# A change to a kernel

A Trainium2 kernel in Tile. Each change is traced through the code before it is run; then its result is given, and at the end why.

## The inputs

The reference program's inputs, by name, type and shape:

~~~text
x: float32 [16, 256, 256]
ctx_1024: float32 [16, 120, 256]
L0_attn_W_KQV: float32 [768, 256]
L0_attn_W_O: float32 [256, 256]
L0_xattn_Wq: float32 [256, 256]
L0_xattn_bq: float32 [256]
L0_xattn_Wk: float32 [256, 256]
L0_xattn_bk: float32 [256]
L0_xattn_Wv: float32 [256, 256]
L0_xattn_bv: float32 [256]
L0_xattn_Wo: float32 [256, 256]
L0_xattn_bo: float32 [256]
L0_ffn_Wq: float32 [256, 512]
L0_ffn_bq: float32 [512]
L0_ffn_K1: float32 [64, 32]
L0_ffn_K2: float32 [64, 32]
L0_ffn_W_up: float32 [16384, 256]
L0_ffn_W_down: float32 [16384, 256]
L1_attn_ocr_context: float32 [4, 512, 256]
L1_attn_Wq: float32 [256, 256]
L1_attn_bq: float32 [256]
L1_attn_Wk: float32 [256, 256]
L1_attn_bk: float32 [256]
L1_attn_Wv: float32 [256, 256]
L1_attn_bv: float32 [256]
L1_attn_Wo: float32 [256, 256]
L1_attn_bo: float32 [256]
L1_attn_ocr_bias: float32 [256]
L1_xattn_w_cq: float32 [256]
L1_xattn_b_cq: float32 []
L1_xattn_w_c: float32 [256]
L1_xattn_b_c: float32 []
L1_xattn_w_q: float32 [256]
L1_xattn_b_q: float32 []
L1_xattn_W_l: float32 [256, 1024]
L1_xattn_b_l: float32 [256]
L1_ffn_W1: float32 [8, 256, 1024]
L1_ffn_b1: float32 [8, 1024]
L1_ffn_W2: float32 [8, 1024, 256]
L1_ffn_b2: float32 [8, 256]
L1_ffn_Wr: float32 [256, 8]
L1_ffn_br: float32 [8]
~~~

## The kernel

This version passes the check below. Parts that the changes do not touch are left out, as marked.

~~~python
import math
from contextlib import ExitStack
from collections import deque
from itertools import zip_longest
import concourse.bass as bass
import concourse.tile as tile
from concourse import mybir
from concourse._compat import with_exitstack
from concourse.masks import make_identity
F32 = mybir.dt.float32
U32 = mybir.dt.uint32
AF = mybir.ActivationFunctionType
ALU = mybir.AluOpType
AX = mybir.AxisListType
PSUM = bass.MemoryType.PSUM
P = 128
D = 256
S = 256
NH = 16
DH = 16
HG, HR = 4, 32
NQ = 120
EPS = 1e-5
NEG = -1.0e30
LOWEST = -3.0e38
PH, PK, PT = 8, 64, 10
PS = 13
HS = PH * PS
NHI, NLO = 128, 32
NE, FF = 8, 1024
R_W, R_FIRST, R_TOKEN, RW = 256, 258, 259, 260
WX = 2 * FF + FF // P + FF // P * D
C_XBQ, C_XBK, C_PBQ, C_ABQ, C_OCR, C_ABK, C_XBV, C_ABV, C_WCQ, C_WC, C_WQ = 0, 4, 8, 12, 16, 20, 24, 26, 28, 30, 32
N_COLV = C_WQ + 2
R_XBO, R_ABO, R_BL, R_BR, R_SC = 0, 256, 512, 768, 776
N_ROWV = R_SC + 3
@with_exitstack
def tile_decoder(ctx: ExitStack, tc: tile.TileContext, a: dict, out: bass.AP):
    nc = tc.nc
    B = a["x"].shape[0]
    NT = 2 * B
    CAP = B * S
    serial = [0]
    def T(pool, shape, tag, dt=F32, bufs=None):
        serial[0] += 1
        return pool.tile(shape, dt, tag=tag, name=f"{tag}_{serial[0]}", bufs=bufs)
    def pool(stack, name, bufs=1, space=None):
        kw = {} if space is None else {"space": space}
        return stack.enter_context(tc.tile_pool(name=name, bufs=bufs, **kw))
# ... lines 50 to 62 left out
    def col(c, n=1):
        return colv[:, c : c + n]
    def row(c, n):
        return rowv[:, c - R_BR : c - R_BR + n]
    def long_row(pool_, c):
        t = T(pool_, [1, D], "long_row")
        nc.scalar.dma_start(t, a["rowv"][:, c : c + D])
        return t
    xt = []
    def moments(wk, mean_var, x):
        st = T(wk, [P, 6], "bnst")
        nc.vector.bn_stats(st, x)
        nc.vector.bn_aggr(mean_var, st)
    def normalized(wk, b):
        xn = T(wk, [P, 2, D], "xn")
        for t in range(2):
            i = 2 * b + t
            nc.vector.tensor_scalar(
                xn[:, t, :], xt[b][:, t, :], mv[:, i, 0:1], rstd[:, i : i + 1], ALU.subtract, ALU.mult
            )
        return xn
    def fresh(wk, b, group=4):
        if b % group == 0:
            ts = range(2 * b, 2 * (b + group))
            for i in ts:
                moments(wk, mv[:, i, :], xt[i // 2][:, i % 2, :])
            std = T(wk, [P, 2 * group], "std")
            nc.scalar.activation(std, mv[:, ts.start : ts.stop, 1], AF.Sqrt, bias=eps)
            nc.vector.reciprocal(rstd[:, ts.start : ts.stop], std)
        return normalized(wk, b)
    def transposed(ps, xn, dst):
        pt = T(ps, [P, 2, 2, P], "t1")
        for dc in range(2):
            for t in range(2):
                nc.tensor.transpose(pt[:, dc, t, :], xn[:, t, dc * P : (dc + 1) * P], ident)
        nc.scalar.copy(dst, pt.rearrange("p c t n -> p c (t n)"))
    def project(o, w, c0, n, rhs, stop=True):
        for dc in range(2):
            nc.tensor.matmul(o, lhsT=w[:, dc, c0 : c0 + n], rhs=rhs[:, dc, :], start=dc == 0, stop=stop and dc == 1)
    def project_rows(o, xT, tok, w, c0, n, bias=None):
        nr = o.shape[0]
        if bias is not None:
            nc.tensor.matmul(o, lhsT=ones[:, 0:nr], rhs=bias, start=True, stop=False)
        for dc in range(2):
            nc.tensor.matmul(
                o, lhsT=xT[:, dc, tok], rhs=w[:, dc, c0 : c0 + n], start=bias is None and dc == 0, stop=dc == 1
            )
# ... lines 110 to 115 left out
                def others_go(k):
                    while k and others:
                        g = others.popleft()
                        if next(g, 0) is None:
                            others.append(g)
                            k -= 1
# ... lines 122 to 139 left out
    class Attention:
        def __init__(self, pools, prepare, ready, kts, causal=None, qbias=None, w=None, badd=None, then=None):
            self.wk, self.ps, self.psa, self.psb = pools
            self.prepare_, self.ready_, self.kts, self.causal, self.then = prepare, ready, kts, causal, then
            self.qbias, self.w, self.badd = qbias, w, badd
            self.c = {}
        def stages(self):
            return [self.prepare, self.ready, self.maxima, self.weigh, self.values, self.finish]
        def prepare(self, b):
            c = self.c[b] = {}
            yield from self.prepare_(b, c)
            nc.gpsimd.memset(c["q"][:, :, :, DH : DH + 1], 0.0)
            if self.badd is not None:
                nc.gpsimd.tensor_tensor(xt[b], xt[b], self.badd.unsqueeze(1).to_broadcast([P, 2, D]), ALU.add)
        def ready(self, b):
            c = self.c[b]
            yield from self.ready_(b, c)
            if "kT" not in c:
                c["kT"] = T(self.wk, [P, HG, S], "kT", bufs=3)
                yield from self.turned(c["kT"], c["k"])
            c["qT"] = T(self.wk, [P, HG, S], "qT", bufs=2)
            yield from self.turned(c["qT"], c["q"], self.qbias)
# ... lines 162 to 179 left out
        def scores(self, sc, lhs, ls, rhs, rs, g0, ng, rp):
            def one(r, g):
                rows_ = slice(HR * (rp + r), HR * (rp + r + 1))
                nc.tensor.matmul(
                    sc[0 : ls.stop - ls.start, r, g, 0 : rs.stop - rs.start],
                    lhsT=lhs[rows_, g0 + g, ls],
                    rhs=rhs[rows_, g0 + g, rs],
                    start=True,
                    stop=True,
                )
            return [lambda r=r, g=g: one(r, g) for g in range(ng) for r in range(2)]
# ... lines 191 to 241 left out
                            def after(sc=sc, pT=pT, kt=kt, kn=kn, ng=ng):
                                nc.scalar.activation(pT[0:kn], sc[0:kn], AF.Exp, scale=1.0 / math.sqrt(DH))
                                if self.causal is not None:
                                    own = pT[:, :, :, 0:P]
                                    nc.gpsimd.affine_select(
                                        own, own, pattern=[[0, 2], [0, ng], [1, P]], compare_op=ALU.is_ge, fill=0.0,
                                        base=0, channel_multiplier=-1,
                                    )
# ... lines 250 to 285 left out
        def finish(self, b):
# ... lines 287 to 303 left out
            del self.c[b]
    def ringed(pool_, shape, tag, n, value):
        ring = []
        for i in range(n):
            t = T(pool_, shape, f"{tag}{i}")
            nc.gpsimd.memset(t, value)
            ring.append(t)
        return ring
    def folded(st_pool, tmp, pb, w, bv, bo):
        bvb = T(tmp, [P, 2, P], "bvb")
        nc.vector.tensor_copy(bvb, col(bv, 2).unsqueeze(2).to_broadcast([P, 2, P]))
        for c in range(2):
            nc.tensor.matmul(pb, lhsT=bvb[:, c, :], rhs=w[:, c, :], start=c == 0, stop=False)
        nc.tensor.matmul(pb, lhsT=ones, rhs=long_row(tmp, bo), start=False, stop=True)
        r = T(st_pool, [P, D], "brow")
        nc.vector.tensor_copy(r, pb)
        return r
    def batch_of(dram, b):
        return dram[b * S : (b + 1) * S, :].rearrange("(t p) d -> p t d", p=P)
# ... lines 323 to 325 left out
    with ExitStack() as st:
# ... lines 327 to 351 left out
        def self_prepare(b, c):
# ... lines 353 to 356 left out
            for t in range(2):
                ts = slice(t * P, (t + 1) * P)
                pp = T(ps, [P, 2 * NH, 2, half], "t1")
                project_rows(pp.rearrange("p h s d -> p (h s d)"), xnT, ts, wa, 0, 2 * D)
                ra = T(wk, [P, 2 * NH, 2, half], "ra", bufs=1)
                rb = T(wk, [P, 2 * NH, 2, half], "rb", bufs=1)
# ... lines 363 to 385 left out
            for t in range(2):
                project_rows(pv[:, t, :], xnT, slice(t * P, (t + 1) * P), wa, 2 * D, D)
            nc.scalar.copy(v[:, :, :, 0:DH], pv.rearrange("p t (h d) -> p t h d", h=NH))
            yield
        def nothing(b, c):
            yield from ()
        def cross_prepare(b, c):
            cT = T(wk, [P, 2, NQ], "cT")
            nc.sync.dma_start(cT, a["ctxT"][b].rearrange("(c p) q -> p c q", p=P))
            xnT = T(wk, [P, 2, S], "xnT")
            transposed(ps, fresh(wk, b), xnT)
            yield
            q, v = c["q"], c["v"] = qs[(b + B) % 4], vs[(b + B) % 5]
            pq = T(ps, [P, 2, D], "t1")
            for t in range(2):
                project_rows(pq[:, t, :], xnT, slice(t * P, (t + 1) * P), wx, 0, D)
            nc.scalar.copy(q[:, :, :, 0:DH], pq.rearrange("p t (h d) -> p t h d", h=NH))
            c["cT"] = cT
# ... lines 404 to 417 left out
        def put_by(b):
            for t in range(2):
                moments(wk, mv[:, 2 * b + t, :], xt[b][:, t, :])
            nc.sync.dma_start(batch_of(xs, b), xt[b])
# ... lines 422 to 431 left out
        def both(i):
            return lambda v: layers[v // B].stages()[i](v % B)
        run([both(i) for i in range(6)], 2 * B, lambda v: 2 if v - 2 < B else 3)
    TS = 2 * P
    NTL = 2 * CAP // TS + NE - 1
    with ExitStack() as st:
        w6 = pool(st, "w6")
        s6 = st.enter_context(ExitStack())
        w3 = pool(s6, "w3")
        ps = pool(s6, "ps3", 1, PSUM)
        four = T(pool(s6, "four", 1, PSUM), [P, 4, 512], "four")
        state = {"turn": 0, "held": set(), "wanted": False, "heads": False}
        def part_of(i, shape):
            n = math.prod(shape[1:])
            names = "abc"[: len(shape) - 1]
            u = four[0 : shape[0], i, 0:n]
            if len(names) == 1:
                return u
            return u.rearrange(f"p ({' '.join(names)}) -> p {' '.join(names)}", **dict(zip(names, shape[1:])))
        def bank(shape, hold=False):
            held = state["held"]
            while len(held) == 4 or hold and state["wanted"]:
                yield
            i = next(k % 4 for k in range(state["turn"], state["turn"] + 4) if k % 4 not in held)
            state["turn"] = i + 1
            if hold:
                held.add(i)
                return part_of(i, shape), i
            return part_of(i, shape)
        def drop(i):
            state["held"].discard(i)
        def all_banks():
            state["wanted"] = True
            while state["held"]:
                yield
            state["wanted"] = False
        wq = T(w3, [P, 2, PH * PK], "wq")
        nc.sync.dma_start(wq, a["p_wq"].rearrange("(c p) e -> p c e", p=P))
        keys12 = T(w3, [P, 2 * P], "keys12")
        nc.sync.dma_start(keys12, a["p_keys"])
        wa = T(w3, [P, 2, 5 * D], "wa")
        nc.scalar.dma_start(wa, a["l1a_w"].rearrange("(c p) e -> p c e", p=P))
        wl = T(w3, [P, 8, D], "wl")
# ... lines 475 to 478 left out
        nc.scalar.dma_start(b2, a["m_b2"])
        def iota_(pool_, shape, tag, step, base=0, by_row=0):
            t = T(pool_, [P, shape], tag)
            nc.gpsimd.iota(
                t, pattern=[[step, shape]], base=base, channel_multiplier=by_row, allow_small_or_imprecise_dtypes=True
            )
            return t
# ... lines 486 to 490 left out
        tiles = iota_(w6, NTL, "tiles", 1)
# ... lines 492 to 498 left out
        with ExitStack() as su:
            tmp = pool(su, "tmp")
            along = iota_(tmp, P, "along", 1)
            nc.vector.tensor_scalar(before_me, along, part, None, ALU.is_gt)
            pb = part_of(0, [P, D])
            nc.tensor.matmul(pb, lhsT=ones, rhs=long_row(tmp, R_BL), start=True, stop=True)
            nc.vector.tensor_copy(badd, pb)
            wao = wa[:, :, 4 * D : 5 * D]
            brow = folded(w3, tmp, part_of(1, [P, D]), wao, C_ABV, R_ABO)
        NBD = P + 2
        band_at = (0, P - 2)
# ... lines 510 to 519 left out
        NC = 16
        L = 4
        STEPS = NLO // L
        NA, NB = 2 * PT, (PT - 2) * 3
        X = {}
        sc = T(wk, [P, 2 * PH, PK], "sc")
        def fetch(b):
            X[b] = T(wk, [P, 2, D], "x", bufs=7)
            nc.sync.dma_start(X[b], batch_of(xs, b))
        def front(u, res):
# ... lines 530 to 535 left out
            for dc in range(2):
                nc.tensor.transpose(pt[:, dc, :], xn[:, dc * P : (dc + 1) * P], ident)
            xnT = res["xnT"] = T(wk, [P, 2, P], "xnT", bufs=5)
            nc.scalar.copy(xnT, pt)
            yield
            pq = T(ps, [P, 4, P], "hid")
            for c in range(4):
                project(pq[:, c, :], wq, c * P, P, xnT)
            qT = T(wk, [P, 4, P], "qT")
            for c in range(4):
# ... lines 546 to 574 left out
        def choice(res):
# ... lines 576 to 580 left out
            def halves(u):
                return (
                    u[:, :, 0:NA].rearrange("p h (i j) -> p h i j", j=PT),
                    u[:, :, NA : NA + NB].rearrange("p h (i j) -> p h i j", j=3),
                )
# ... lines 586 to 621 left out
            X = T(wk, [P, 3, PH, NA + NB], "X")
            nc.vector.tensor_tensor(X[:, 0], on, ex, ALU.mult)
            for k in range(2):
                for o, m, (i0, i1, nj) in zip(halves(X[:, 1 + k]), halves(on), parts):
                    w = ix4[:, :, 0, i0:i1].unsqueeze(3) if k == 0 else ix4[:, :, 1, 0:nj].unsqueeze(2)
                    nc.vector.tensor_tensor(o, m, w.to_broadcast([P, PH, i1 - i0, nj]), ALU.mult)
            yield
# ... lines 629 to 631 left out
            def at(i, j):
                return i * PT + j if i < 2 else NA + (i - 2) * 3 + j
            def cells(i, j, n=1):
                return Xf[:, :, at(i, j) : at(i, j) + n]
# ... lines 636 to 653 left out
        def turned(slots):
            wij = T(ps, [HS, 3, P], "wij")
            for i in range(3):
                nc.tensor.transpose(wij[:, i, :], slots[:, i].rearrange("p h s -> p (h s)"), ident)
            w = T(wk, [HS, P], "w", bufs=2)
            nc.scalar.copy(w, wij[:, 0, :])
            return wij, w
        def places(turned, c):
            wij, w = turned
            cs = slice(c * NC, (c + 1) * NC)
            hot = []
            for k in (1, 2):
                t = T(wk, [HS, NC, PK], f"hot{k}", bufs=2)
                nc.vector.tensor_tensor(
                    t,
                    wij[:, k, cs].unsqueeze(2).to_broadcast([HS, NC, PK]),
                    iota[0:HS].unsqueeze(1).to_broadcast([HS, NC, PK]),
                    ALU.is_equal,
                )
                hot.append(t)
            nc.gpsimd.tensor_tensor(
                hot[1], hot[1], w[:, cs].unsqueeze(2).to_broadcast([HS, NC, PK]), ALU.mult
            )
            return hot
        def spread(gate, hot, c):
            hi, hj = hot
            pg = T(ps, [NHI, NC, NLO], "t")
            for t in range(NC):
                for q in range(4):
                    i0, j0 = (q // 2) * NLO, (q % 2) * NLO
                    nc.tensor.matmul(
                        pg[q * NLO : (q + 1) * NLO, t, :],
                        lhsT=hi[:, t, i0 : i0 + NLO],
                        rhs=hj[:, t, j0 : j0 + NLO],
                        start=True,
                        stop=True,
                    )
            nc.scalar.copy(gate[:, :, c * NC : (c + 1) * NC].rearrange("p l t -> p t l"), pg)
        LAG = 2
        AHEAD = 2
        down, up = deque(), deque()
        def load(n):
            for parts, name, shape, i in ((down, "dn", [P, 2, L, NHI], n), (up, "up", [NHI, L, D], n - LAG)):
                if 0 <= i < NT * STEPS:
                    t = T(wk, shape, name, bufs=AHEAD + 1)
                    nc.sync.dma_start(t, a[f"p_{name}"][i % STEPS])
                    parts.append(t)
        def hidden(u, s, held):
            unit = units[u]
            if s < STEPS:
                load(u * STEPS + s + AHEAD)
                dn = down.popleft().rearrange("p c l e -> p c (l e)")
                ph = T(ps, [NHI, L, P], "hid")
                for i in range(L):
                    project(ph[:, i, :], dn, i * NHI, NHI, unit["xnT"])
                hg = T(wk, [NHI, L, P], "hg", bufs=LAG + 1)
                nc.scalar.activation(hg, ph, AF.Gelu)
                nc.gpsimd.tensor_tensor(hg, hg, unit["gate"][:, s * L : (s + 1) * L, :], ALU.mult)
                held.append(hg)
        def summed(u, s, acc, held):
            if s >= LAG:
                hg = held.pop(0)
                w_up = up.popleft()
                for i in range(L):
                    l = (s - LAG) * L + i
                    nc.tensor.matmul(acc, lhsT=hg[:, i, :], rhs=w_up[:, i, :], start=l == 0, stop=l == NLO - 1)
        def normalization(x, name):
            mvb = T(wk, [P, 2, 2], f"mv_{name}")
            for t in range(2):
                moments(wk, mvb[:, t, :], x[:, t, :])
            r = T(wk, [P, 2], f"rstd_{name}")
            nc.scalar.activation(r, mvb[:, :, 1], AF.Sqrt, bias=eps)
            return mvb, r
        def normal(x, mvb, r, name):
            nc.vector.reciprocal(r, r)
            xn = T(wk, [P, 2, D], f"{name}", bufs=3 if name == "a" else 5)
            for t in range(2):
                nc.vector.tensor_scalar(
                    xn[:, t, :], x[:, t, :], mvb[:, t, 0:1], r[:, t : t + 1], ALU.subtract, ALU.mult
                )
            return xn
        def features_first(xn, tag, bufs):
            pt = yield from bank([P, 2, 2, P])
            for dc in range(2):
                for t in range(2):
                    nc.tensor.transpose(pt[:, dc, t, :], xn[:, t, dc * P : (dc + 1) * P], ident)
            xnT = T(wk, [P, 2, S], tag, bufs=bufs)
            nc.scalar.copy(xnT, pt.rearrange("p c t n -> p c (t n)"))
            return xnT
        def band_group(g, xnT, ao):
            hs = slice(HG * g, HG * (g + 1))
            def queries(pt):
                for t in range(2):
                    nc.tensor.transpose(
                        pt[:, t * P : (t + 1) * P], q_all[:, t, hs, :].rearrange("p h r -> p (h r)"), ident
                    )
            def score(lhs, rhs):
                for j in range(2):
                    for r in range(HG):
                        rr = slice(HR * r, HR * (r + 1))
                        nc.tensor.matmul(
                            four[:, r, j * S : (j + 1) * S], lhsT=lhs[rr, j * P : (j + 1) * P], rhs=rhs[rr, :],
                            start=True, stop=True,
                        )
            pk = yield from bank([P, 2, S])
            project(pk[:, 0, :], wa, D + g * P, P, xnT)
            queries(pk[:, 1, :])
            kT = T(wk, [P, S], "kT", bufs=2)
            nc.scalar.activation(kT, pk[:, 0, :], AF.Identity, bias=col(C_ABK + g))
            qT = T(wk, [P, S], "qgT")
            nc.scalar.activation(qT, pk[:, 1, :], AF.Identity, bias=qb[:, g : g + 1])
            yield
            yield
            yield from all_banks()
            score(qT, kT)
            state["held"].update(range(4))
            yield
            nc.vector.tensor_reduce(
                q_all[:, :, hs, DH].rearrange("p t r -> p r t"), four.rearrange("p r (t k) -> p r t k", t=2),
                AX.X, ALU.max,
            )
            state["held"].clear()
            yield
            pt = yield from bank([P, S])
            queries(pt)
            qmT = T(wk, [P, S], "qmT")
            nc.scalar.activation(qmT, pt, AF.Identity, bias=qb[:, g : g + 1])
            yield
            yield
            yield from all_banks()
            score(kT, qmT)
            pT = T(wk, [P, HG, 2, S], "pT")
            for kt in range(2):
                nc.scalar.activation(
                    pT[:, :, kt, :], four[:, :, kt * S : (kt + 1) * S], AF.Exp, scale=1.0 / math.sqrt(DH)
                )
                own = pT[:, :, kt, band_at[kt] : band_at[kt] + NBD]
                nc.gpsimd.tensor_tensor(
                    own, own, bandf[:, kt, :].unsqueeze(1).to_broadcast([P, HG, NBD]), ALU.mult
                )
            yield
            yield
            yield
            oT = yield from bank([P, S])
            for kt in range(2):
                for r in range(HG):
                    nc.tensor.matmul(
                        oT[HR * r : HR * (r + 1), :], lhsT=v_all[:, kt, HG * g + r, :], rhs=pT[:, r, kt, :],
                        start=kt == 0, stop=kt == 1,
                    )
            oS = T(wk, [P, S], "oS")
            nc.scalar.copy(oS, oT)
            yield
            yield
            o, i_o = yield from bank([P, 2, HG, HR], True)
            for t in range(2):
                nc.tensor.transpose(
                    o[:, t].rearrange("p h r -> p (h r)"), oS[:, t * P : (t + 1) * P], ident
                )
            yield
            rs = T(wk, [P, 2, HG], "rs")
            nc.vector.reciprocal(rs, o[:, :, :, DH])
            for t in range(2):
                nc.vector.tensor_tensor(
                    ao[:, t, hs, :], o[:, t, :, 0:DH], rs[:, t].unsqueeze(2).to_broadcast([P, HG, DH]), ALU.mult
                )
            drop(i_o)
        BETWEEN = 9
        def band(b):
            x = X[b]
            cx = T(wk, [NQ, D], "cx", bufs=2)
            nc.sync.dma_start(cx, a["ctx"][b])
            cT = T(wk, [P, 2, NQ], "cT", bufs=2)
            nc.sync.dma_start(cT, a["ctxT"][b].rearrange("(c p) q -> p c q", p=P))
            mvb, r = normalization(x, "a")
            yield
            xn = normal(x, mvb, r, "a")
            nc.gpsimd.tensor_tensor(x, x, brow.unsqueeze(1).to_broadcast([P, 2, D]), ALU.add)
            yield
            xnT = yield from features_first(xn, "a", 3)
            yield
            yield
            while state["heads"]:
                yield
            state["heads"] = True
            for i, to in ((0, q_all), (3, v_all)):
                pq = yield from bank([P, 2, D])
                for t in range(2):
                    project_rows(pq[:, t, :], xnT, slice(t * P, (t + 1) * P), wa, i * D, D)
                nc.scalar.copy(to[:, :, :, 0:DH], pq.rearrange("p t (h d) -> p t h d", h=NH))
                if i == 0:
                    nc.gpsimd.memset(q_all[:, :, :, DH : DH + 1], 0.0)
                yield
            yield
            ao = T(wk, [P, 2, D], "a", bufs=3).rearrange("p t (h d) -> p t h d", d=DH)
            groups, n = [], 0
            while groups or n <= BETWEEN * (HG - 1):
                if n % BETWEEN == 0 and n < BETWEEN * HG:
                    groups.append(band_group(n // BETWEEN, xnT, ao))
                groups = [g for g in groups if next(g, 0) is None]
                n += 1
                yield
            state["heads"] = False
            pt = yield from bank([P, 2, 2, P])
            for t in range(2):
                aof = ao[:, t].rearrange("p h d -> p (h d)")
                for k in range(2):
                    nc.tensor.transpose(pt[:, k, t, :], aof[:, k * P : (k + 1) * P], ident)
            aoT = T(wk, [P, 2, S], "a", bufs=3)
            nc.scalar.copy(aoT, pt.rearrange("p k t n -> p k (t n)"))
            yield
            yield
            y, i_y = yield from bank([P, 2, D], True)
            for t in range(2):
                project_rows(y[:, t], aoT, slice(t * P, (t + 1) * P), wao, 0, D)
            yield
            nc.vector.tensor_add(x, x, y)
            drop(i_y)
            going.append(flow(b, x, cx, cT))
        def flow(b, x, cx, cT):
            qc = T(wk, [P, 2, NQ], "qc")
            for dc in range(2):
                nc.gpsimd.tensor_scalar(
                    qc[:, dc, :], cT[:, dc, :], col(C_WCQ + dc), col(C_WC + dc), ALU.mult, ALU.add
                )
            mvb, r = normalization(x, "f")
            yield
            xn = normal(x, mvb, r, "f")
            nc.gpsimd.tensor_tensor(x, x, badd.unsqueeze(1).to_broadcast([P, 2, D]), ALU.add)
            pr, i_pr = yield from bank([1, NQ], True)
            for dc in range(2):
                nc.tensor.matmul(pr, lhsT=col(C_WQ + dc), rhs=cT[:, dc, :], start=dc == 0, stop=dc == 1)
            yield
            qrow = T(wk, [1, NQ], "qrow")
            nc.vector.tensor_scalar(qrow, pr, bsum, None, ALU.add)
            drop(i_pr)
            xnT = yield from features_first(xn, "f", 5)
            yield
            yield
            nm = T(wk, [P, 2], "nm")
            e = T(wk, [P, 2, NQ], "e")
            z = T(wk, [P, 2], "z")
            p_s, i_p_s = yield from bank([P, 2, NQ], True)
            for t in range(2):
                project_rows(p_s[:, t], xnT, slice(t * P, (t + 1) * P), qc, 0, NQ, qrow)
            yield
            nc.vector.tensor_reduce(nm, p_s, AX.X, ALU.max, negate=True)
            for t in range(2):
                nc.scalar.activation(
                    e[:, t], p_s[:, t], AF.Exp, bias=nm[:, t : t + 1], accum_out=z[:, t : t + 1]
                )
            drop(i_p_s)
            yield
            pm, i_pm = yield from bank([1, 2, P], True)
            for t in range(2):
                nc.tensor.matmul(pm[:, t, :], lhsT=nm[:, t : t + 1], rhs=ident, start=True, stop=True)
            yield
            nc.vector.reciprocal(z, z)
            for t in range(2):
                nc.scalar.activation(e[:, t], e[:, t], AF.Copy, scale=z[:, t : t + 1])
            low = T(wk, [1, 1], "low")
            nc.vector.tensor_reduce(low, pm, AX.XY, ALU.min)
            be = T(wk, [1, 2, P], "be")
            bz = T(wk, [1, 1], "bz")
            nc.scalar.activation(be, pm, AF.Exp, bias=low, scale=-1.0, accum_out=bz)
            drop(i_pm)
            yield
            nc.vector.reciprocal(bz, bz)
            pt = yield from bank([NQ, 2, P])
            for t in range(2):
                nc.tensor.transpose(pt[:, t, :], e[:, t], ident)
            aT = T(wk, [NQ, 2, P], "aT")
            nc.scalar.copy(aT, pt)
            yield
            pb = yield from bank([P, 2])
            for t in range(2):
                nc.tensor.matmul(pb[:, t : t + 1], lhsT=be[:, t, :], rhs=bz, start=True, stop=True)
            batt = T(wk, [P, 2], "batt")
            nc.scalar.copy(batt, pb)
            yield
            pc, i_pc = yield from bank([P, 2, S], True)
            for dc in range(2):
                nc.tensor.matmul(
                    pc[:, dc, :], lhsT=cx[:, dc * P : (dc + 1) * P], rhs=aT.rearrange("p t n -> p (t n)"),
                    start=True, stop=True,
                )
            att = T(wk, [P, 2, S], "f", bufs=5)
# ... lines 941 to 944 left out
                    nc.tensor.matmul(
                        pd[:, dc : dc + 1], lhsT=xn[:, t, dc * P : (dc + 1) * P], rhs=batt[:, t : t + 1],
                        start=t == 0, stop=t == 1,
                    )
            q2c = T(wk, [P, 2], "q2c")
            nc.scalar.copy(q2c, pd)
            yield
            both = T(wk, [P, 2, S], "f", bufs=5)
            nc.vector.tensor_tensor(both, xnT, pc, ALU.mult)
            drop(i_pc)
            wb = T(wk, [P, 2, D], "f", bufs=5)
            for dc in range(2):
                nc.vector.scalar_tensor_tensor(
                    wb[:, dc, :], wl[:, 6 + dc, :], q2c[:, dc : dc + 1], wl[:, dc, :], ALU.mult, ALU.add
                )
            yield
            y, i_y = yield from bank([P, 2, D], True)
            parts = [(u, w, c) for u, w in ((att, wl[:, 2:4]), (both, wl[:, 4:6]), (xnT, wb)) for c in range(2)]
            for t in range(2):
                for i, (u, w, c) in enumerate(parts):
                    nc.tensor.matmul(
                        y[:, t], lhsT=u[:, c, t * P : (t + 1) * P], rhs=w[:, c, :], start=i == 0, stop=i == 5
                    )
                yield
            nc.vector.tensor_add(x, x, y)
            drop(i_y)
            mvb, r = normalization(x, "r")
            yield
            nc.vector.reciprocal(r, r)
            shift = T(wk, [P, 2], "shift")
            nc.vector.scalar_tensor_tensor(shift, mvb[:, :, 0], -1.0, r, ALU.mult, ALU.mult)
            xr = T(wk, [P, 2, RW], "xr")
            for t in range(2):
                nc.scalar.activation(
                    xr[:, t, 0:D], x[:, t, :], AF.Identity, bias=shift[:, t : t + 1], scale=r[:, t : t + 1]
                )
            yield
            yield
            xT = yield from features_first(xr[:, :, 0:D], "f", 5)
            yield
            yield
            pl, i_pl = yield from bank([P, 2, NE], True)
            for t in range(2):
                project_rows(pl[:, t], xT, slice(t * P, (t + 1) * P), wr, 0, NE, row(R_BR, NE))
            yield
            def over(u):
                return u.unsqueeze(2).to_broadcast([P, 2, NE])
            red = T(wk, [P, 2], "red")
            rw = T(wk, [P, 2, NE], "rw")
            nc.vector.tensor_reduce(red, pl, AX.X, ALU.max)
            nc.vector.tensor_tensor(rw, pl, over(red), ALU.subtract)
            drop(i_pl)
            nc.scalar.activation(rw, rw, AF.Exp)
            yield
            nc.vector.tensor_reduce(red, rw, AX.X, ALU.add)
            nc.vector.reciprocal(red, red)
            nc.vector.tensor_tensor(rw, rw, over(red), ALU.mult)
            top = T(wk, [P, 2, 8], "top")
            topi = T(wk, [P, 2, 8], "topi", U32)
            for t in range(2):
                nc.vector.max(out=top[:, t, :], in_=rw[:, t, :])
            for t in range(2):
                nc.vector.max_index(out=topi[:, t, :], in_max=top[:, t, :], in_values=rw[:, t, :])
# ... lines 1008 to 1010 left out
            for k in range(2):
                nc.vector.tensor_tensor(
                    pick[:, k], over(first[:, k]), iota8.unsqueeze(1).to_broadcast([P, 2, NE]), ALU.is_equal
                )
            either = T(wk, [P, 2, NE], "either")
            nc.vector.tensor_add(either, pick[:, 0], pick[:, 1])
            yield
            nc.vector.tensor_tensor(rw, rw, either, ALU.mult)
            nc.vector.tensor_reduce(red, rw, AX.X, ALU.add)
            nc.vector.reciprocal(red, red)
            nc.vector.tensor_tensor(rw, rw, over(red), ALU.mult)
            pr, i_pr = yield from bank([P, 2, 2, NE], True)
            for i, w in enumerate((before_me, all_ones)):
                nc.tensor.matmul(pr[:, i], lhsT=w, rhs=either, start=True, stop=True)
            yield
            pt = yield from bank([NE, 2, P])
            for t in range(2):
                nc.tensor.transpose(pt[:, t, :], rw[:, t, :], ident)
            rT = T(wk, [NE, 2, P], "rT")
            nc.scalar.copy(rT, pt)
            now = free.pop()
            then = T(w6, [P, 2, NE], f"free{(b + 1) % 2}")
            free.append(then)
            nc.vector.tensor_add(now[:, 1], now[:, 0], pr[:, 1, 0])
            nc.vector.tensor_add(then[:, 0], now[:, 1], pr[:, 1, 1])
# ... lines 1036 to 1039 left out
            for i, u in enumerate((place, rw)):
                for k in range(2):
                    nc.vector.tensor_tensor(got[:, i, k], pick[:, k], u, ALU.mult)
            slot = T(wk, [P, 2, 2], "slot")
            nc.vector.tensor_reduce(slot, got[:, 0], AX.X, ALU.add)
            nc.vector.tensor_reduce(
                xr[:, :, R_W : R_W + 2].rearrange("p t k -> p k t"), got[:, 1], AX.X, ALU.add
            )
            sloti = T(wk, [P, 2, 2], "sloti", U32)
            nc.vector.tensor_copy(sloti, slot)
            nc.vector.tensor_copy(xr[:, :, R_FIRST], first[:, 0])
            nc.gpsimd.iota(
                xr[:, :, R_TOKEN], pattern=[[P, 2]], base=b * S, channel_multiplier=1,
                allow_small_or_imprecise_dtypes=True,
            )
            for t in range(2):
# ... lines 1056 to 1058 left out
                        out_offset=bass.IndirectOffsetOnAxis(ap=sloti[:, k, t : t + 1], axis=0),
                        in_=xr[:, t, :],
                        in_offset=None,
                    )
                    tc.declare_no_dep(ins.ins, group="rows", reason="no two tokens have one place")
                    tc.add_to_no_dep_group("rows", ins.ins)
            yield
            yield
            y, i_y = yield from bank([P, 2, D], True)
            for t in range(2):
                nc.tensor.matmul(y[:, t], lhsT=rT[:, t, :], rhs=b2, start=True, stop=True)
            yield
            nc.vector.tensor_add(x, x, y)
            drop(i_y)
# ... lines 1073 to 1078 left out
        std = T(wk, [P, NT], "std")
        nc.scalar.activation(std, mv[:, :, 1], AF.Sqrt, bias=eps)
        nc.vector.reciprocal(rstd, std)
        nc.vector.scalar_tensor_tensor(shift, mv[:, :, 0], -1.0, rstd, ALU.mult, ALU.mult)
        units, going = {}, []
        def later():
            for g in list(going):
                if next(g, 0) is not None:
                    going.remove(g)
        def add(u, acc):
            b, t = divmod(u, 2)
            nc.vector.tensor_add(X[b][:, t, :], X[b][:, t, :], acc)
            if t == 1:
                going.append(band(b))
        acc, fronting = None, iter(())
        with tc.manual_schedule(engines={mybir.EngineType.PE, mybir.EngineType.DVE}):
            for v in range(-1, NT + 3):
                if v == -1:
                    fetch(0)
                if v % 2 and v + 3 < NT:
                    fetch((v + 3) // 2)
                for k in (v + 1, v):
                    if 0 <= k < NT:
                        units.setdefault(k, {})
                listing = lists(units[v]) if 0 <= v < NT else iter(())
                choosing = choice(units[v - 1]) if 0 <= v - 1 < NT else iter(())
                before, fronting = fronting, front(v + 1, units[v + 1]) if v + 1 < NT else iter(())
                spreading, summing = units.get(v - 2), units.get(v - 3)
                if spreading is not None:
                    spreading["gate"] = T(wk, [NHI, NLO, P], "gate", bufs=2)
                held = []
                if v == 2:
                    for n in range(AHEAD):
                        load(n)
                for s in range(STEPS):
                    if s == 0 and v >= 4:
                        add(v - 4, acc)
                    if s == 0 and spreading is not None:
                        hot = places(spreading["turned"], 0)
                    if s == LAG and summing is not None:
                        acc = T(ps, [P, D], "acc")
                    if summing is not None:
                        hidden(v - 3, s, held)
                    later()
                    now = hot if spreading is not None else None
                    if s < STEPS - 1 and spreading is not None:
                        hot = places(spreading["turned"], s + 1)
                    if summing is not None:
                        summed(v - 3, s, acc, held)
                    later()
                    next(choosing, None)
                    if s in (0, 2, 3, 5):
                        next(before if s == 0 else fronting, None)
                    if spreading is not None:
                        spread(spreading["gate"], now, s)
                    if s == STEPS - 1 and 0 <= v - 1 < NT:
                        units[v - 1]["turned"] = turned(units[v - 1]["slots"])
                    later()
                    next(listing, None)
                if summing is not None:
                    for s in range(STEPS, STEPS + LAG):
                        if v == NT + 2:
                            load((v - 3) * STEPS + s + AHEAD)
                        summed(v - 3, s, acc, held)
                    del units[v - 3]
            add(NT - 1, acc)
            while going:
                later()
        count = T(w6, [P, NE], "count")
        nc.vector.tensor_sub(count, free[0][:, 0], regions)
        s6.close()
        ws = pool(st, "ws", 2)
        wk = pool(st, "wk6", 2)
# ... lines 1152 to 1166 left out
        def by_tile(u):
            return u.unsqueeze(1).to_broadcast([P, NTL, NE])
        def of_tile(u, n=NE):
            return u.unsqueeze(2).to_broadcast([P, NTL, n])
# ... lines 1171 to 1173 left out
        nc.vector.tensor_reduce(et, past, AX.X, ALU.add)
        nc.vector.tensor_scalar(et, et, float(NE - 1), None, ALU.min)
        eti = T(w6, [P, NTL], "eti", U32)
        nc.vector.tensor_copy(eti, et)
# ... lines 1178 to 1192 left out
        nc.vector.tensor_scalar(ct, ct, -1.0, None, ALU.add)
        nc.vector.tensor_tensor(rank, rank, of_tile(ct, 2), ALU.min)
        nc.vector.tensor_scalar(rank, rank, 0.0, None, ALU.max)
        nc.vector.scalar_tensor_tensor(rank, of_tile(et, 2), float(CAP), rank, ALU.mult, ALU.add)
        source = T(w6, [P, NTL, 2], "source", U32)
# ... lines 1198 to 1265 left out
    def cols(u):
        return np.asarray(u).reshape(-1, P).T
    def rows(*us):
        return np.concatenate([np.asarray(u).reshape(1, -1) for u in us], axis=1)
# ... lines 1270 to 1273 left out
    def by_rows(u, behind=0.0):
        u = np.asarray(u)
        r = np.zeros((*u.shape[:-1], NH, HR), f)
        r[..., 0:DH] = u.reshape(*u.shape[:-1], NH, DH)
        r[..., DH] = behind
        return r.reshape(*u.shape[:-1], NH * HR)
    def qkvo(layer):
        w = [np.asarray(v[f"{layer}_W{n}"]).T for n in "qkvo"]
        return np.concatenate([w[0], by_rows(w[1]), w[2], w[3]], axis=1)
# ... lines 1283 to 1350 left out
def kernel(**inputs):
# ... lines 1352 to 1356 left out
    aps = {
        n: nc.dram_tensor(f"in_{n}", u.shape, mybir.dt.from_np(u.dtype), kind="ExternalInput").ap()
        for n, u in arrays.items()
    }
    shape = arrays["x"].shape
    n = shape[0] * shape[1]
    out = nc.dram_tensor("out_y", (n + P, D), F32, kind="ExternalOutput").ap()
# ... lines 1364 to 1368 left out
~~~

## The check

Each version is built for the chip and then run in the instruction-level simulator with its race detector on. The run must end, and the outputs must be finite and agree with the reference within bounds. A version can fail by a data race, a semaphore race, a deadlock, NaN or inf, wrong values, a read of memory that it has not written, or a refusal by the build. The simulator fills memory that was never written with NaN and refuses most reads of bytes that still belong to an earlier tile. Tile gives a tile its slot at its first write; tiles of one tag take their slots in the order in which the code first writes them, while other ready work may be reordered; a deadlock over slots is found when the kernel is built.

## Change 1, to the kernel above

~~~diff
--- before.py
+++ after.py
@@ -440,7 +440,9 @@
         w3 = pool(s6, "w3")
         ps = pool(s6, "ps3", 1, PSUM)
         four = T(pool(s6, "four", 1, PSUM), [P, 4, 512], "four")
-        state = {"turn": 0, "held": set(), "wanted": False, "heads": False}
+        state = {"slot": 0, "turn": 0, "wanted": False, "heads": False, "more": True}
+        HELD = 1 << 30
+        free_at = [0] * 4
         def part_of(i, shape):
             n = math.prod(shape[1:])
             names = "abc"[: len(shape) - 1]
@@ -449,22 +451,23 @@
                 return u
             return u.rearrange(f"p ({' '.join(names)}) -> p {' '.join(names)}", **dict(zip(names, shape[1:])))
         def bank(shape, hold=False):
-            held = state["held"]
-            while len(held) == 4 or hold and state["wanted"]:
-                yield
-            i = next(k % 4 for k in range(state["turn"], state["turn"] + 4) if k % 4 not in held)
+            while state["wanted"] or min(free_at) > state["slot"]:
+                yield
+            i = next(k % 4 for k in range(state["turn"], state["turn"] + 4) if free_at[k % 4] <= state["slot"])
             state["turn"] = i + 1
-            if hold:
-                held.add(i)
-                return part_of(i, shape), i
-            return part_of(i, shape)
+            free_at[i] = HELD if hold else state["slot"] + READ
+            return (part_of(i, shape), i) if hold else part_of(i, shape)
         def drop(i):
-            state["held"].discard(i)
+            free_at[i] = state["slot"] + READ
         def all_banks():
-            state["wanted"] = True
-            while state["held"]:
+            while max(free_at) > state["slot"]:
+                state["wanted"] = True
                 yield
             state["wanted"] = False
+        def pause(n):
+            for _ in range(n):
+                yield
+        READ, READ_ALL, COPIED, TAKEN, WEIGHED = 2, 4, 3, 2, 5
         wq = T(w3, [P, 2, PH * PK], "wq")
         nc.sync.dma_start(wq, a["p_wq"].rearrange("(c p) e -> p c e", p=P))
         keys12 = T(w3, [P, 2 * P], "keys12")
@@ -705,6 +708,8 @@
                 dn = down.popleft().rearrange("p c l e -> p c (l e)")
                 ph = T(ps, [NHI, L, P], "hid")
                 for i in range(L):
+                    if i == L // 2:
+                        yield
                     project(ph[:, i, :], dn, i * NHI, NHI, unit["xnT"])
                 hg = T(wk, [NHI, L, P], "hg", bufs=LAG + 1)
                 nc.scalar.activation(hg, ph, AF.Gelu)
@@ -762,26 +767,25 @@
             nc.scalar.activation(kT, pk[:, 0, :], AF.Identity, bias=col(C_ABK + g))
             qT = T(wk, [P, S], "qgT")
             nc.scalar.activation(qT, pk[:, 1, :], AF.Identity, bias=qb[:, g : g + 1])
-            yield
-            yield
+            yield from pause(COPIED)
             yield from all_banks()
             score(qT, kT)
-            state["held"].update(range(4))
+            free_at[:] = [HELD] * 4
             yield
             nc.vector.tensor_reduce(
                 q_all[:, :, hs, DH].rearrange("p t r -> p r t"), four.rearrange("p r (t k) -> p r t k", t=2),
                 AX.X, ALU.max,
             )
-            state["held"].clear()
-            yield
+            free_at[:] = [state["slot"] + READ] * 4
+            yield from pause(TAKEN)
             pt = yield from bank([P, S])
             queries(pt)
             qmT = T(wk, [P, S], "qmT")
             nc.scalar.activation(qmT, pt, AF.Identity, bias=qb[:, g : g + 1])
-            yield
-            yield
+            yield from pause(COPIED)
             yield from all_banks()
             score(kT, qmT)
+            free_at[:] = [state["slot"] + READ_ALL] * 4
             pT = T(wk, [P, HG, 2, S], "pT")
             for kt in range(2):
                 nc.scalar.activation(
@@ -791,9 +795,7 @@
                 nc.gpsimd.tensor_tensor(
                     own, own, bandf[:, kt, :].unsqueeze(1).to_broadcast([P, HG, NBD]), ALU.mult
                 )
-            yield
-            yield
-            yield
+            yield from pause(WEIGHED)
             oT = yield from bank([P, S])
             for kt in range(2):
                 for r in range(HG):
@@ -801,10 +803,10 @@
                         oT[HR * r : HR * (r + 1), :], lhsT=v_all[:, kt, HG * g + r, :], rhs=pT[:, r, kt, :],
                         start=kt == 0, stop=kt == 1,
                     )
+            state["heads"] = g < HG - 1
             oS = T(wk, [P, S], "oS")
             nc.scalar.copy(oS, oT)
-            yield
-            yield
+            yield from pause(COPIED)
             o, i_o = yield from bank([P, 2, HG, HR], True)
             for t in range(2):
                 nc.tensor.transpose(
@@ -818,7 +820,7 @@
                     ao[:, t, hs, :], o[:, t, :, 0:DH], rs[:, t].unsqueeze(2).to_broadcast([P, HG, DH]), ALU.mult
                 )
             drop(i_o)
-        BETWEEN = 9
+        BETWEEN = 12
         def band(b):
             x = X[b]
             cx = T(wk, [NQ, D], "cx", bufs=2)
@@ -826,13 +828,12 @@
             cT = T(wk, [P, 2, NQ], "cT", bufs=2)
             nc.sync.dma_start(cT, a["ctxT"][b].rearrange("(c p) q -> p c q", p=P))
             mvb, r = normalization(x, "a")
-            yield
+            yield from pause(TAKEN)
             xn = normal(x, mvb, r, "a")
             nc.gpsimd.tensor_tensor(x, x, brow.unsqueeze(1).to_broadcast([P, 2, D]), ALU.add)
-            yield
+            yield from pause(TAKEN)
             xnT = yield from features_first(xn, "a", 3)
-            yield
-            yield
+            yield from pause(COPIED)
             while state["heads"]:
                 yield
             state["heads"] = True
@@ -845,15 +846,18 @@
                     nc.gpsimd.memset(q_all[:, :, :, DH : DH + 1], 0.0)
                 yield
             yield
+            yield
             ao = T(wk, [P, 2, D], "a", bufs=3).rearrange("p t (h d) -> p t h d", d=DH)
-            groups, n = [], 0
-            while groups or n <= BETWEEN * (HG - 1):
-                if n % BETWEEN == 0 and n < BETWEEN * HG:
-                    groups.append(band_group(n // BETWEEN, xnT, ao))
+            groups, n, wait = [], 0, 0
+            while groups or n < HG:
+                if wait <= 0 and n < HG:
+                    groups.append(band_group(n, xnT, ao))
+                    n += 1
+                    wait = BETWEEN if state["more"] else BETWEEN // 2
                 groups = [g for g in groups if next(g, 0) is None]
-                n += 1
-                yield
-            state["heads"] = False
+                wait -= 1
+                yield
+            yield
             pt = yield from bank([P, 2, 2, P])
             for t in range(2):
                 aof = ao[:, t].rearrange("p h d -> p (h d)")
@@ -861,8 +865,7 @@
                     nc.tensor.transpose(pt[:, k, t, :], aof[:, k * P : (k + 1) * P], ident)
             aoT = T(wk, [P, 2, S], "a", bufs=3)
             nc.scalar.copy(aoT, pt.rearrange("p k t n -> p k (t n)"))
-            yield
-            yield
+            yield from pause(COPIED)
             y, i_y = yield from bank([P, 2, D], True)
             for t in range(2):
                 project_rows(y[:, t], aoT, slice(t * P, (t + 1) * P), wao, 0, D)
@@ -877,9 +880,10 @@
                     qc[:, dc, :], cT[:, dc, :], col(C_WCQ + dc), col(C_WC + dc), ALU.mult, ALU.add
                 )
             mvb, r = normalization(x, "f")
-            yield
+            yield from pause(TAKEN)
             xn = normal(x, mvb, r, "f")
             nc.gpsimd.tensor_tensor(x, x, badd.unsqueeze(1).to_broadcast([P, 2, D]), ALU.add)
+            yield
             pr, i_pr = yield from bank([1, NQ], True)
             for dc in range(2):
                 nc.tensor.matmul(pr, lhsT=col(C_WQ + dc), rhs=cT[:, dc, :], start=dc == 0, stop=dc == 1)
@@ -888,8 +892,7 @@
             nc.vector.tensor_scalar(qrow, pr, bsum, None, ALU.add)
             drop(i_pr)
             xnT = yield from features_first(xn, "f", 5)
-            yield
-            yield
+            yield from pause(COPIED)
             nm = T(wk, [P, 2], "nm")
             e = T(wk, [P, 2, NQ], "e")
             z = T(wk, [P, 2], "z")
@@ -903,7 +906,7 @@
                     e[:, t], p_s[:, t], AF.Exp, bias=nm[:, t : t + 1], accum_out=z[:, t : t + 1]
                 )
             drop(i_p_s)
-            yield
+            yield from pause(TAKEN)
             pm, i_pm = yield from bank([1, 2, P], True)
             for t in range(2):
                 nc.tensor.matmul(pm[:, t, :], lhsT=nm[:, t : t + 1], rhs=ident, start=True, stop=True)
@@ -917,20 +920,20 @@
             bz = T(wk, [1, 1], "bz")
             nc.scalar.activation(be, pm, AF.Exp, bias=low, scale=-1.0, accum_out=bz)
             drop(i_pm)
-            yield
+            yield from pause(COPIED)
             nc.vector.reciprocal(bz, bz)
             pt = yield from bank([NQ, 2, P])
             for t in range(2):
                 nc.tensor.transpose(pt[:, t, :], e[:, t], ident)
             aT = T(wk, [NQ, 2, P], "aT")
             nc.scalar.copy(aT, pt)
-            yield
+            yield from pause(TAKEN)
             pb = yield from bank([P, 2])
             for t in range(2):
                 nc.tensor.matmul(pb[:, t : t + 1], lhsT=be[:, t, :], rhs=bz, start=True, stop=True)
             batt = T(wk, [P, 2], "batt")
             nc.scalar.copy(batt, pb)
-            yield
+            yield from pause(COPIED)
             pc, i_pc = yield from bank([P, 2, S], True)
             for dc in range(2):
                 nc.tensor.matmul(
@@ -948,7 +951,7 @@
                     )
             q2c = T(wk, [P, 2], "q2c")
             nc.scalar.copy(q2c, pd)
-            yield
+            yield from pause(TAKEN)
             both = T(wk, [P, 2, S], "f", bufs=5)
             nc.vector.tensor_tensor(both, xnT, pc, ALU.mult)
             drop(i_pc)
@@ -957,7 +960,7 @@
                 nc.vector.scalar_tensor_tensor(
                     wb[:, dc, :], wl[:, 6 + dc, :], q2c[:, dc : dc + 1], wl[:, dc, :], ALU.mult, ALU.add
                 )
-            yield
+            yield from pause(TAKEN)
             y, i_y = yield from bank([P, 2, D], True)
             parts = [(u, w, c) for u, w in ((att, wl[:, 2:4]), (both, wl[:, 4:6]), (xnT, wb)) for c in range(2)]
             for t in range(2):
@@ -969,7 +972,7 @@
             nc.vector.tensor_add(x, x, y)
             drop(i_y)
             mvb, r = normalization(x, "r")
-            yield
+            yield from pause(TAKEN)
             nc.vector.reciprocal(r, r)
             shift = T(wk, [P, 2], "shift")
             nc.vector.scalar_tensor_tensor(shift, mvb[:, :, 0], -1.0, r, ALU.mult, ALU.mult)
@@ -978,11 +981,9 @@
                 nc.scalar.activation(
                     xr[:, t, 0:D], x[:, t, :], AF.Identity, bias=shift[:, t : t + 1], scale=r[:, t : t + 1]
                 )
-            yield
-            yield
+            yield from pause(COPIED)
             xT = yield from features_first(xr[:, :, 0:D], "f", 5)
-            yield
-            yield
+            yield from pause(COPIED)
             pl, i_pl = yield from bank([P, 2, NE], True)
             for t in range(2):
                 project_rows(pl[:, t], xT, slice(t * P, (t + 1) * P), wr, 0, NE, row(R_BR, NE))
@@ -995,7 +996,7 @@
             nc.vector.tensor_tensor(rw, pl, over(red), ALU.subtract)
             drop(i_pl)
             nc.scalar.activation(rw, rw, AF.Exp)
-            yield
+            yield from pause(COPIED)
             nc.vector.tensor_reduce(red, rw, AX.X, ALU.add)
             nc.vector.reciprocal(red, red)
             nc.vector.tensor_tensor(rw, rw, over(red), ALU.mult)
@@ -1014,7 +1015,7 @@
                 )
             either = T(wk, [P, 2, NE], "either")
             nc.vector.tensor_add(either, pick[:, 0], pick[:, 1])
-            yield
+            yield from pause(TAKEN)
             nc.vector.tensor_tensor(rw, rw, either, ALU.mult)
             nc.vector.tensor_reduce(red, rw, AX.X, ALU.add)
             nc.vector.reciprocal(red, red)
@@ -1022,7 +1023,7 @@
             pr, i_pr = yield from bank([P, 2, 2, NE], True)
             for i, w in enumerate((before_me, all_ones)):
                 nc.tensor.matmul(pr[:, i], lhsT=w, rhs=either, start=True, stop=True)
-            yield
+            yield from pause(TAKEN)
             pt = yield from bank([NE, 2, P])
             for t in range(2):
                 nc.tensor.transpose(pt[:, t, :], rw[:, t, :], ident)
@@ -1062,8 +1063,7 @@
                     )
                     tc.declare_no_dep(ins.ins, group="rows", reason="no two tokens have one place")
                     tc.add_to_no_dep_group("rows", ins.ins)
-            yield
-            yield
+            yield from pause(COPIED)
             y, i_y = yield from bank([P, 2, D], True)
             for t in range(2):
                 nc.tensor.matmul(y[:, t], lhsT=rT[:, t, :], rhs=b2, start=True, stop=True)
@@ -1082,6 +1082,7 @@
         nc.vector.scalar_tensor_tensor(shift, mv[:, :, 0], -1.0, rstd, ALU.mult, ALU.mult)
         units, going = {}, []
         def later():
+            state["slot"] += 1
             for g in list(going):
                 if next(g, 0) is not None:
                     going.remove(g)
@@ -1117,8 +1118,8 @@
                         hot = places(spreading["turned"], 0)
                     if s == LAG and summing is not None:
                         acc = T(ps, [P, D], "acc")
-                    if summing is not None:
-                        hidden(v - 3, s, held)
+                    for _ in hidden(v - 3, s, held) if summing is not None else (0,):
+                        later()
                     later()
                     now = hot if spreading is not None else None
                     if s < STEPS - 1 and spreading is not None:
@@ -1142,6 +1143,7 @@
                         summed(v - 3, s, acc, held)
                     del units[v - 3]
             add(NT - 1, acc)
+            state["more"] = False
             while going:
                 later()
         count = T(w6, [P, NE], "count")
~~~

### Trace

1. Hunks in order.
   - `state` loses `"held"` and gains `"slot"`, `"more"`; `free_at`, `HELD` are new. PSUM tile `four`, 4 banks.
   - `bank`, `drop`, `all_banks` reserve banks by slot number; `bank` now waits on `wanted` for every caller. `pause` and the constants `READ, READ_ALL, COPIED, TAKEN, WEIGHED = 2, 4, 3, 2, 5` are new.
   - `hidden` yields at `i == 2`, tag `hid`.
   - `band_group`: longer pauses, `free_at` updates, and `heads` cleared by group 3 after its `oT` matmuls. Tags `kT` (bufs=2), `qgT`, `qmT`, `pT`, `oS`.
   - `BETWEEN` is 12; `band` paces groups by `wait`, with 6 once `more` is False. Tag `a`.
   - `flow`: pauses lengthened.
   - `later` increments `slot`; the main loop drives the `hidden` generator; `more` goes False after `add(NT - 1, acc)`.

2. Names. Do printed uses of `state["held"]` remain? `bank`, `drop`, `all_banks` and both places in `band_group` are rewritten. Closures read `READ` and `HELD` after assignment. Closed for the printed lines.

3. `hidden` as a generator. `s` runs 0 to 7 and is below `STEPS` = 8, so it yields once, and `later()` runs between matmuls i=1 and i=2 of `ph`. Coroutine matmuls go to `four`, in other banks, so `start` flags there cannot clear bits under `ph`. `held.append(hg)` runs before the loop ends, so `summed` finds it. Without `summing`, `(0,)` gives one `later()`. A steady `v` has 8 × 4 = 32 slots, and bands start 64 slots apart. Closed.

4. Can a flow that holds a bank wait for `wanted`? It holds `i_pr` for the router counts, pauses 2 slots, then calls `bank([NE, 2, P])`; an `all_banks` starting in between would wait for that bank for ever. By hand, in slots from a band's start: groups are created at 12, 24, 36, 48; a flow starts near 12 to 17. Its `pr` hold falls near 73 to 76 and its `pt` request two slots later. Group 3's last `all_banks` is over by about 66, and the next band's group 0 first calls it at 64 + 15 = 79. The window misses, by a small margin. Lines 1008 to 1010 are left out and could move it. No failure shown here.

5. Early release of `heads`. Group 3 clears it after its matmuls that read `v_all`. The next band's `nc.scalar.copy(to...)` comes later in program order, and Tile tracks the write after read. Groups 0 to 2 are past their `q_all` and `v_all` reads, since the list steps earlier groups first. Closed.

6. Tag `a`, 3 slots. The order becomes xn, xnT, ao, next xn, next xnT, aoT, next ao. The next xnT reuses a tile last read by group 3's projection; aoT follows transposes that finish both `ao` and next xn. No later read is needed to free a slot. Closed.

7. `kT`, bufs=2, at steady pacing. Group 0: bank 12, score 15, second score 21. Group 1: bank 25, second score 34. Group 2: bank 38. Group 2's `kT` needs group 0's slot, whose last read `score(kT, qmT)` was issued at 21. Group 3 takes a bank near 51 to 53, after group 1's second score near 34. Closed for these bands.

8. The last band. `add(NT - 1, acc)` appends it and `more` turns False before it steps, so `wait = BETWEEN // 2` = 6 and groups are created at 12, 18, 24, 30. By hand, with every bank free at 15:
   - 12: g0 takes a bank. 15: g0 first score, all banks `HELD`. 16: reduce, `free_at` = 18.
   - 18: g0 takes the bank for `queries`; g1 takes its first bank; the older flow takes one.
   - 21: g0 second score, `free_at` = 25. g1 enters `all_banks` and sets `wanted`.
   - 24: g2 is created and waits. 25: g1 first score. 26: g1 reduce, `free_at` = 28.
   - 28: g0 takes `oT`, g1 takes its `queries` bank, g2 takes its first bank and writes its `kT`, and flow may take the fourth.
   - 30: banks taken at 28 are free and g1 reaches `all_banks` only at 28 + 3 = 31, so `wanted` is False. g3 is created and takes its first bank, then emits `project`, `queries` and the `kT` and `qgT` activations.
   - 31: g1 and g2 both enter `all_banks`. Once banks are free (about 33 to 36), g1 issues `score(kT, qmT)`; g2's first score comes about 4 slots later.

9. Does a different residue move this? If the previous flow holds a bank until 17, g0 scores at about 17 and 23, g1 at about 27, banks are taken at about 30, g3's among them, and g1 calls `all_banks` at about 33. The order is the same: g3's `kT` is emitted before g1's second score.

10. Slots for g3's `kT`. Four tiles share two slots. g0's is free after its second score. g1's is still to be read by g1's `score(kT, qmT)`; g2's by both its scores. So when g3's `kT` activation is emitted neither slot is released, and it must wait for g1's second score.

11. Does that score wait for the activation? g3's `nc.scalar.activation(kT, pk[:, 0, :], ...)` reads its bank of `four`. `score` writes `four[:, r, j * S : (j + 1) * S]` for r = 0..3, all four banks, g3's included. It comes later in program order, so it must wait for that read. PE is under `manual_schedule`, so the matmul is not moved ahead of g3's `project`; and both touch the same bank. The cycle: g3's `kT` write needs g1's slot, g1's release needs g1's second score, and that score needs g3's `kT` activation to have read the bank. `READ` only counts slots at trace time and frees nothing in the slot allocator.

12. Is a second cycle there? `qgT` carries no `bufs`; g3's is written before g2's first score reads g2's, and that score also overwrites g3's bank. The pool's line is left out, so its depth is unseen. The `kT` cycle needs only the printed `bufs=2`.

13. Remaining places. `xr`, `slot` and `rT` keep their order within one flow, and at steady pacing consecutive flows meet only near the older one's end. `cx` and `cT` with 2 slots serve bands b and b+1 only. No further fault shown.

14. Weighing. The bank reservations hold apart from the narrow window of step 4. The halved spacing in the last band puts three groups between first bank and second score over two `kT` slots, and closes a cycle through the whole-tile score write. It follows from emission order, so it is met on every schedule, and a deadlock over slots is found at build. The forecast is a deadlock.

Verdict before the run: it deadlocks (chance of passing: 10 in 100).

### Result

The version deadlocked.

~~~text
DeadlockException: Deadlock detected!
Tile qc_5949_44973 (needed by I-44974, InstTensorScalarPtr from kernel.py::879) is waiting for a slot of tag 'qc' of pool 'wk3' (bufs=1); all of that tag's slots are held by qc_5902_44671.
Tile kT_5921_44774 (needed by I-44775, InstActivation from kernel.py::767) is waiting for a slot of tag 'kT' of pool 'wk3' (bufs=2); all of that tag's slots are held by kT_5909_44707, kT_5919_44766.
If the tiles on a line above must be live at the same time, raise bufs= for their tag or give some of them another tag.
  line 1366, in kernel: with tile.TileContext(nc) as tc:
~~~

## Trying a fix

Steps 8 to 11 found it: `kT_5921` is group 3's, the holders `kT_5909` and `kT_5919` groups 1's and 2's. `qc_5949` waits downstream. Its `bufs=1` shows `wk3`'s default, so `qgT` closes step 12's cycle too: a third `kT` slot falls short; spacing must change.

~~~diff
--- before.py
+++ after.py
@@ -441,5 +441,5 @@
         ps = pool(s6, "ps3", 1, PSUM)
         four = T(pool(s6, "four", 1, PSUM), [P, 4, 512], "four")
-        state = {"slot": 0, "turn": 0, "wanted": False, "heads": False, "more": True}
+        state = {"slot": 0, "turn": 0, "wanted": False, "heads": False}
         HELD = 1 << 30
         free_at = [0] * 4
@@ -854,5 +854,5 @@
                     groups.append(band_group(n, xnT, ao))
                     n += 1
-                    wait = BETWEEN if state["more"] else BETWEEN // 2
+                    wait = BETWEEN
                 groups = [g for g in groups if next(g, 0) is None]
                 wait -= 1
@@ -1144,5 +1144,4 @@
                     del units[v - 3]
             add(NT - 1, acc)
-            state["more"] = False
             while going:
                 later()
~~~

With 12 slots between groups, the last band has the steady order: group 1's second score, near 34, precedes group 3's bank, near 51, and each `qgT` is read before the next is written. The message names only tiles around the last band, so earlier bands likely got through. No tile or bank is added. A changed meeting with the older flow, or a race or wrong value hidden by the deadlock, remains possible; both seem less likely than a pass. Chance of passing: 84 in 100.

The patched version passed the check.

The run confirms that steady spacing removes the deadlock, and that no further fault hid behind it; it does not test the `qgT` cycle apart, and the patched version was not run on a chip. The patch cures the fault in the emitted order and gives up the halved spacing of the last band, with `state["more"]`. That the ids belong to groups 1, 2 and 3 is likely, since the message names no groups. Nothing in `band` ties `BETWEEN` to `bufs`. The words "spacing must change" above go beyond what was shown, though not for this reason alone could they be dropped: a third `kT` slot alone falls short, and a third for `kT` together with a second for `qgT` would break the two cycles named but leave those that `qmT` and `pT`, which carry no `bufs` either, close. That was not tried, and whether SBUF has room for it rests on lines left out.

## Why change 1 failed

The rule comes from the code: a slot comes free only after its tile's last access, so, where no other slot of the tag comes free, the instruction that makes that access must not wait for the writer that wants the slot. Before the change, the pauses put a group's second score about 6 slots after its first bank, and groups started 9 apart. The longer pauses make that about 9 when no bank is waited for. With two `kT` slots the writer that wants group 1's slot is group 3's, two spacings later. At a spacing of 6 that is 12 slots, and the pauses alone would still fit. What exceeds it is the waiting for banks: group 1 takes its first bank at about 20 and makes its second score only at about 37, while group 3 takes its bank at about 31. At a spacing of 12 the second score, near 34, comes well before group 3's bank, near 51.

On a chip. The build stops while the instructions are being ordered, so no program exists and nothing reaches a chip.

The trace in hindsight. The forecast was right. Steps 8, 10 and 11 decided it, and a recount gives the same order. Step 12's doubt about depth is answered by the message, since `qc` carries no `bufs` either. The message does not list `qgT`, and in program order group 3's `qgT` activation comes after the blocked `kT` one. Step 4's window rested on unseen lines; the build got past emission, so it did not stop the build there, and the patched version, which has the same lines, passed. The trace did not name the `qc` wait, which is likely downstream, its release stuck in the manually ordered PE stream.

To carry over. When a change alters how closely pipelined groups start, recount for the drain phase as well as the steady one how many tiles of each tag are live, and check whether the releasing instruction must itself wait for the blocked writer.
